# A change to a kernel

A Trainium2 kernel in raw Bass. Each change is traced through the code before it is run; then its result is given, and at the end why.

## The inputs

From the reference program:

~~~python
kernel_name = 'mk_lm_tower_d1_tok_ids2048_r4_2ecb7e'
~~~

The reference program's inputs, by name, type and shape:

~~~text
x: int32 [16, 128]
L0_tok_W: float32 [32000, 512]
L0_tok_delta_values: float32 [32768]
L0_tok_token_indices: int32 [64]
L0_attn_w_q: float32 [512, 512]
L0_attn_w_k: float32 [128, 512]
L0_attn_w_v: float32 [128, 512]
L0_attn_w_o: float32 [512, 512]
L0_ffn_gate_weight: float32 [64, 512]
L0_ffn_w_gate: float32 [64, 512, 192]
L0_ffn_w_up: float32 [64, 512, 192]
L0_ffn_w_down: float32 [64, 192, 512]
~~~

## The kernel

This version passes the check below. Parts that the changes do not touch are left out, as marked.

~~~python
from contextlib import ExitStack
import concourse.bass as bass
from concourse import mybir
P = 128
F32 = mybir.dt.float32
BF16 = mybir.dt.bfloat16
I32 = mybir.dt.int32
U32 = mybir.dt.uint32
ALU = mybir.AluOpType
ACT = mybir.ActivationFunctionType
X = mybir.AxisListType.X
EPS = 1e-5
MASK = float(2.0 ** 100)
FAR = float(2 ** 22)
SLOTS = 4
class Chain:
    def __init__(self, eng, sem):
        self.eng, self.sem, self.count = eng, sem, 0
    def mark(self, ins):
        ins.then_inc(self.sem, 1)
        self.count += 1
    def wait(self):
        self.eng.wait_ge(self.sem, self.count)
    def restart(self):
        self.wait()
        self.eng.sem_clear(self.sem)
        self.count = 0
def hold(eng, sem, value, held):
    eng.wait_ge(sem, value)
    eng.sem_inc(held, 1)
def dedup_moe_lm_tower(nc, x, tok_w, tok_delta, tok_idx, w_q, w_k, w_v, w_o, gate_w, w_gate, w_up, w_down, out):
    B, S = x.shape
    VOCAB, D = tok_w.shape
    NTRAIN = tok_idx.shape[0]
    KVD = w_k.shape[0]
    E, _, I = w_gate.shape
    TOPK = 8
    DH = 16
    H = D // DH
    G = KVD // DH
    R = H // G
    C = D // P
    IC, IP = 2, I // 2
    ROWS = B * S
    NCH = ROWS // P + 1
    HALVES = G // 4
    PAIRS = (ROWS * TOPK // P + E) // 2
    TILES = 2 * PAIRS + 8
    assert S == P and C == 4 and R == 4 and G == 8 and H * DH == D
    xn_dram = nc.dram_tensor("xn_rows", (ROWS + P, D), F32).ap()
    y_dram = nc.dram_tensor("y_rows", (ROWS + P, D), F32).ap()
    list_dram = nc.dram_tensor("expert_lists", (NCH * P * E, 2), I32).ap()
    list_rows = list_dram.rearrange("(c r e) t -> r c (e t)", r=P, e=E)
    with ExitStack() as ctx:
        def sb(name, shape, dt=F32):
            return ctx.enter_context(nc.sbuf_tensor(name, shape, dt))
        def sem(name):
            return ctx.enter_context(nc.semaphore(name))
        bank = [ctx.enter_context(nc.psum_tensor(f"bank{i}", [P, 512], F32)) for i in range(8)]
        ident = sb("ident", [P, P])
        earlier = sb("earlier", [P, P])
        earlier_b = sb("earlier_b", [P, P], BF16)
# ... lines 63 to 80 left out
        delta = sb("delta", [NTRAIN, D])
        ids_row_i = sb("ids_row_i", [P, ROWS], I32)
        ids_col_i = sb("ids_col_i", [P, B], I32)
        train_i = sb("train_i", [P, NTRAIN], I32)
# ... lines 85 to 111 left out
        valid_now = sb("valid_now", [P, 1])
        valid = sb("valid", [P, 1])
        trained = sb("trained", [P, P])
        trainedT = sb("trainedT", [NTRAIN, P])
        w_row = sb("w_row", [P, D])
        h = sb("h", [P, D])
        h_next = scratch[:, 0:D]
        xn1 = scratch[:, D:2 * D]
        xn1T = scratch[:, 2 * D:3 * D].rearrange("p (c t) -> p c t", c=C)
        stats = sb("stats", [P, 6])
        mv = sb("mv", [P, 2])
        minus_half = sb("minus_half", [P, 1])
        var_eps = sb("var_eps", [P, 1])
        rstd = sb("rstd", [P, 1])
        xn = sb("xn", [P, D])
        xnT = sb("xnT", [P, C, P])
        q_pad = sb("q_pad", [P, HALVES, R, 4, 32])
        k_pad = sb("k_pad", [P, HALVES, 4, 32])
        v_aug = sb("v_aug", [P, G, DH + 1])
        qT = sb("qT", [P, HALVES, R, P])
        kT = sb("kT", [P, HALVES, P])
        negmax = sb("negmax", [P, G, R])
        probs = sb("probs", [P, 2, R, P])
        probsT = sb("probsT", [P, 2, R, P])
        rden = sb("rden", [P, H])
        attn = sb("attn", [P, H, DH])
        h2 = sb("h2", [P, D])
        lmax = sb("lmax", [P, 1])
        lexp = sb("lexp", [P, E])
        lsum = sb("lsum", [P, 1])
        lrec = sb("lrec", [P, 1])
        score = sb("score", [P, E])
        top = sb("top", [P, TOPK])
        top_i = sb("top_i", [P, TOPK], U32)
        top_f = sb("top_f", [P, TOPK])
        topsum = sb("topsum", [P, 1])
        toprec = sb("toprec", [P, 1])
        is_e = sb("is_e", [P, TOPK, E])
        picked = sb("picked", [P, TOPK, E])
        mask = sb("mask", [P, E])
        mask_b = sb("mask_b", [P, E], BF16)
        rank = sb("rank", [P, E])
        taken = sb("taken", [P, E])
        rank_k = sb("rank_k", [P, TOPK])
# ... lines 156 to 200 left out
        reps_ready = sem("reps_ready")
        held = sem("held")
        dve_steps = sem("dve_steps")
        act_steps = sem("act_steps")
        pool_steps = sem("pool_steps")
        pick_ready = sem("pick_ready")
        rec_psum = sem("rec_psum")
        id_ready = sem("id_ready")
        row_gathered = sem("row_gathered")
        trained_ready = sem("trained_ready")
        trainedT_psum = sem("trainedT_psum")
        trainedT_ready = sem("trainedT_ready")
        delta_psum = sem("delta_psum")
        var_ready = sem("var_ready")
        rstd_ready = sem("rstd_ready")
        xn1_ready = sem("xn1_ready")
        xn1T_psum = sem("xn1T_psum")
        xn1T_ready = sem("xn1T_ready")
        q_psum = sem("q_psum")
        kv_psum = sem("kv_psum")
        q_ready = sem("q_ready")
        kv_ready = sem("kv_ready")
        h_ready = sem("h_ready")
        qkT_psum = sem("qkT_psum")
        qkT_ready = sem("qkT_ready")
        scores_psum = sem("scores_psum")
        max_ready = sem("max_ready")
        probs_ready = sem("probs_ready")
        probsT_psum = sem("probsT_psum")
        probsT_even = sem("probsT_even")
        probsT_odd = sem("probsT_odd")
        attn_psum = sem("attn_psum")
        attn_ready = sem("attn_ready")
        attnT_psum = sem("attnT_psum")
        attnT_ready = sem("attnT_ready")
        proj_psum = sem("proj_psum")
        xn2_ready = sem("xn2_ready")
        xn2T_psum = sem("xn2T_psum")
        xn2T_ready = sem("xn2T_ready")
        logits_psum = sem("logits_psum")
        lmax_ready = sem("lmax_ready")
        lexp_ready = sem("lexp_ready")
        mask_ready = sem("mask_ready")
        rank_psum = sem("rank_psum")
        list_ready = sem("list_ready")
# ... lines 246 to 277 left out
        PREP = 12
        block = ctx.enter_context(nc.Block())
        @block.sync
        def _(sp):
            sp.sem_inc(rows_stored, 16)
            sp.sem_inc(h2_stored, 16)
            sp.dma_start(ids_col_i[:, :], x.rearrange("b s -> s b"), allow_slow_non_contiguous=True).then_inc(ids_in, 16)
            sp.dma_start(ids_row_i[:, :], x.rearrange("(o b) s -> o (b s)", o=1).broadcast_to([P, ROWS])).then_inc(ids_in, 16)
            sp.dma_start(train_i[:, :], tok_idx.rearrange("(o n) -> o n", o=1).broadcast_to([P, NTRAIN])).then_inc(ids_in, 16)
            sp.dma_start(delta_nat[:, :, :], tok_delta.rearrange("(c p n) -> p c n", c=C, p=P)).then_inc(weights_in, 16)
# ... lines 288 to 298 left out
            def load_expert(e, s):
                sp.dma_start(wgu[:, s, 0, :], gate_v[e]).then_inc(slot_in[s], 16)
                sp.dma_start(wgu[:, s, 1, :], up_v[e]).then_inc(slot_in[s], 16)
                sp.dma_start(wdn[:, s, :], down_v[e]).then_inc(slot_in[s], 16)
            for s in range(SLOTS):
                load_expert(s, s)
            sp.wait_ge(ntiles_ready, 1)
            ntiles = sp.value_load(ntiles_i[0:1, 0:1], min_val=1, max_val=B)
            sp.wait_ge(pads_written, 48)
            with sp.Fori(0, ntiles) as n:
                sp.wait_ge(h2_ready, n + 1)
                sp.dma_start(y_dram[bass.ts(n, P), :], h2[:, :]).then_inc(h2_stored, 16)
                sp.wait_ge(xn2_ready, n + 1)
                sp.dma_start(xn_dram[bass.ts(n, P), :], xn[:, :]).then_inc(rows_stored, 16)
            def landed(turn, s):
                sp.wait_ge(slot_in[s], turn * 48)
                sp.sem_inc(expert_in, 1)
# ... lines 316 to 332 left out
        def _(pool):
# ... lines 334 to 336 left out
            iota = nc.gpsimd.iota
            kw = dict(allow_small_or_imprecise_dtypes=True)
            steps.mark(nc.gpsimd.memset(ones[:, :], 1.0))
            steps.mark(nc.gpsimd.memset(ones_b[:, :], 1.0))
# ... lines 341 to 354 left out
            steps.mark(iota(pad_list[:, :, 0], [[0, E]], base=ROWS, channel_multiplier=1))
            steps.mark(nc.gpsimd.affine_select(out=ident[:, :], in_=ones[:, :], compare_op=ALU.is_equal, fill=0.0,
                                               base=0, pattern=[[-1, P]], channel_multiplier=1))
            steps.mark(nc.gpsimd.affine_select(out=earlier[:, :], in_=ones[:, :], compare_op=ALU.is_gt, fill=0.0,
# ... lines 359 to 367 left out
            pool.wait_ge(ntiles_ready, 1)
            ntiles = pool.value_load(ntiles_i[0:1, 0:1], min_val=1, max_val=B)
            def gather_rows(t):
                hold(pool, id_ready, t + 1, held)
                nc.gpsimd.indirect_dma_start(w_row[:, :], None, tok_w, bass.IndirectOffsetOnAxis(ap=id_i[:, 0:1], axis=0),
                                             bounds_check=VOCAB - 1, oob_is_err=False).then_inc(row_gathered, 16)
            def inverse_root(k):
                pool.wait_ge(var_ready, k)
                nc.gpsimd.tensor_tensor(rstd[:, :], var_eps[:, :], minus_half[:, :], ALU.pow).then_inc(rstd_ready, 1)
            def scatter_lists(ks):
                for k in ks:
                    nc.gpsimd.indirect_dma_start(list_flat, bass.IndirectOffsetOnAxis(ap=dest[:, k:k + 1], axis=0),
                                                 list_rec[:, k, :], None, bounds_check=NCH * P * E - 1,
                                                 oob_is_err=False).then_inc(lists_scattered, 16)
            def lists_done(k):
                pool.wait_ge(lists_scattered, k * (16 * TOPK) + 16 * TOPK)
                pool.sem_inc(lists_free, 1)
            gather_rows(0)
            inverse_root(1)
            pool.wait_ge(pads_written, 48)
            with pool.Fori(0, ntiles) as n:
                gather_rows(n + 1)
                inverse_root(n * 2 + 2)
                hold(pool, list_ready, n + 1, held)
                scatter_lists(range(TOPK))
                lists_done(n)
                inverse_root(n * 2 + 3)
            hold(pool, list_ready, ntiles + 1, held)
            scatter_lists(range(TOPK))
            lists_done(ntiles)
            pool.dma_start(lists[:, :, :].rearrange("p (c e) t -> p c (e t)", c=NCH), list_rows).then_inc(in_turn, 16)
            pool.wait_ge(table_ready, 1)
            pairs = pool.value_load(tab_pairs[0:1, 0:1], min_val=1, max_val=PAIRS)
            hold(pool, rows_stored, ntiles * 16 + 16, held)
            hold(pool, h2_stored, ntiles * 16 + 16, held)
            pool.wait_ge(in_turn, 16)
            def column(g):
                return pool.value_load(tab_col[0:1, bass.ds(g, 1)], min_val=0, max_val=NCH * E - 1)
            def gather(g, u):
                c = column(g)
                steps.mark(nc.gpsimd.tensor_copy(gidx[u][:, :], lists[:, bass.ds(c, 1), 0]))
                steps.wait()
                nc.gpsimd.indirect_dma_start(xg[u].rearrange("p a c -> p (a c)"), None, xn_dram,
                                             bass.IndirectOffsetOnAxis(ap=gidx[u][:, 0:1], axis=0),
                                             bounds_check=ROWS + P - 1, oob_is_err=False).then_inc(xg_in[u], 16)
            def scatter(g, u):
                c = column(g)
                steps.mark(nc.gpsimd.tensor_copy(sidx[u][:, :], lists[:, bass.ds(c, 1), 0]))
                steps.wait()
                nc.gpsimd.indirect_dma_start(y_dram, bass.IndirectOffsetOnAxis(ap=sidx[u][:, 0:1], axis=0), y[u],
                                             None, bounds_check=ROWS + P - 1, oob_is_err=True,
                                             compute_op=ALU.add).then_inc(in_turn, 16)
            gather(0, 0)
# ... lines 421 to 425 left out
            with pool.Fori(0, pairs) as m:
                for u in range(2):
                    g = m * 2 + u
                    pool.wait_ge(xgT_psum, g + 2)
                    hold(pool, xg_in[1 - u], m * 16 + 16 + 16 * u, held)
                    gather(g + 3, 1 - u)
                    pool.wait_ge(y_ready, g + 3)
# ... lines 433 to 435 left out
                steps.restart()
            hold(pool, in_turn, pairs * 32 + 16, held)
            for u in range(2):
                hold(pool, xg_in[u], pairs * 16 + 32 - 16 * u, held)
            pool.wait_ge(reps_ready, 1)
            for b in range(B):
# ... lines 442 to 447 left out
        def _(act):
# ... lines 449 to 454 left out
            for i, o in enumerate(outs):
                act.wait_ge(prep_psum, i + 1)
                nc.scalar.copy(o, bank[i % 4][0:o.shape[0], 0:o.shape[1]]).then_inc(prep_out, 1)
            act.wait_ge(ntiles_ready, 1)
            ntiles = act.value_load(ntiles_i[0:1, 0:1], min_val=1, max_val=B)
            def embed_delta(t):
                act.wait_ge(trainedT_psum, t + 1)
                nc.scalar.copy(trainedT[:, :], bank[3][0:NTRAIN, 128:256]).then_inc(trainedT_ready, 1)
            def embed_transposed(t):
                act.wait_ge(xn1T_psum, t + 1)
                nc.scalar.copy(xn1T.rearrange("p c t -> p (c t)"), bank[3][:, :]).then_inc(xn1T_ready, 1)
            def queries(t):
                act.wait_ge(q_psum, t + 1)
                for f in range(HALVES):
                    last = nc.scalar.mul(q_pad[:, f, :, :, 0:DH], bank[2][:, f * 256:f * 256 + 256]
                                         .rearrange("p (i r d) -> p r i d", r=R, d=DH), DH ** -0.5)
                last.then_inc(q_ready, 1)
            def keys_values(t):
                act.wait_ge(kv_psum, t + 1)
                nc.scalar.mul(v_aug[:, :, 0:DH], bank[0][:, KVD:2 * KVD].rearrange("p (g d) -> p g d", d=DH), rec[:, 2:3])
                nc.scalar.mul(v_aug[:, :, DH], ones[:, 0:G], rec[:, 2:3])
                for f in range(HALVES):
                    last = nc.scalar.copy(k_pad[:, f, :, 0:DH], bank[0][:, f * 64:f * 64 + 64]
                                          .rearrange("p (i d) -> p i d", d=DH))
                last.then_inc(kv_ready, 1)
            def transposed_queries(t):
                act.wait_ge(qkT_psum, t + 1)
                nc.scalar.copy(kT[:, :, :].rearrange("p f t -> p (f t)"), bank[2][:, 0:2 * P])
                nc.scalar.copy(qT[:, 0, :, :].rearrange("p r t -> p (r t)"), bank[0][:, :]).then_inc(qkT_ready, 1)
                nc.scalar.copy(h[:, :], h_next).then_inc(h_ready, 1)
            def transposed_probs(n, g):
                act.wait_ge(probsT_psum, n * G + g + 1)
                nc.scalar.copy(probsT[:, 1, :, :].rearrange("p r t -> p (r t)"), bank[5][:, :]).then_inc(probsT_odd, 1)
            embed_delta(0)
            embed_transposed(0)
            queries(0)
            keys_values(0)
            transposed_queries(0)
            with act.Fori(0, ntiles) as n:
                for g in range(G):
                    act.wait_ge(max_ready, n * G + g + 1)
                    if g >= 2:
                        act.wait_ge(probsT_psum, n * G + g - 1)
                    for r in range(R):
                        last = nc.scalar.activation(probs[:, g % 2, r, :], bank[g % 3][:, r * P:(r + 1) * P], ACT.Exp,
                                                    bias=negmax[:, g, r:r + 1])
                    last.then_inc(probs_ready, 1)
                    if g == 0:
                        embed_delta(n + 1)
                    if g % 2 == 0 and g >= 2:
                        transposed_probs(n, g - 1)
                transposed_probs(n, G - 1)
                embed_transposed(n + 1)
                act.wait_ge(attnT_psum, n + 1)
                nc.scalar.copy(xnT[:, :, :].rearrange("p c t -> p (c t)"), bank[4][:, :]).then_inc(attnT_ready, 1)
                queries(n + 1)
                keys_values(n + 1)
                act.wait_ge(xn2T_psum, n + 1)
                nc.scalar.copy(xnT[:, :, :].rearrange("p c t -> p (c t)"), bank[4][:, :]).then_inc(xn2T_ready, 1)
                transposed_queries(n + 1)
                act.wait_ge(lmax_ready, n + 1)
                nc.scalar.activation(lexp[:, :], bank[5][:, 0:E], ACT.Exp, bias=lmax[:, 0:1],
                                     accum_out=lsum[:, 0:1]).then_inc(lexp_ready, 1)
            act.wait_ge(table_ready, 1)
            pairs = act.value_load(tab_pairs[0:1, 0:1], min_val=1, max_val=PAIRS)
            def transposed_rows(g, u):
                act.wait_ge(xgT_psum, g + 1)
                nc.scalar.copy(xgT[u].rearrange("p c t -> p (c t)"), bank[u][:, :]).then_inc(xgT_ready, 1)
            def silu_gate(g, u, after=True):
                if after:
                    act.wait_ge(hid_ready, g)
                act.wait_ge(gu_psum, g + 1)
                nc.scalar.activation(silu[:, :], bank[2 + u][:, 0:I], ACT.Silu).then_inc(silu_ready, 1)
# ... lines 528 to 536 left out
        def _(dve):
            steps = Chain(dve, dve_steps)
            dve.sem_inc(y_ready, 2)
            step, wait = steps.mark, steps.wait
            ts, tt, stt, red = (nc.vector.tensor_scalar, nc.vector.tensor_tensor, nc.vector.scalar_tensor_tensor,
                                nc.vector.tensor_reduce)
            dve.wait_ge(ids_in, 48)
            for raw, ids in ((ids_row_i, scratch), (ids_col_i, ids_col), (train_i, train)):
                step(ts(ids[:, :], raw[:, :], 0.0, float(VOCAB), ALU.is_lt, ALU.mult))
                wait()
                step(tt(ids[:, :], ids[:, :], raw[:, :], ALU.add))
                wait()
                if ids is not train:
                    step(ts(ids[:, :], ids[:, :], float(VOCAB - 1), 0.0, ALU.min, ALU.max))
                    wait()
            dve.wait_ge(consts, 1)
            same_v = same[:, :].rearrange("p (b j) -> p b j", b=B)
            ids_v = scratch[:, :].rearrange("p (b j) -> p b j", b=B)
            step(tt(same_v, ids_v, ids_col[:, :].unsqueeze(2).broadcast_to([P, B, S]), ALU.is_equal))
            wait()
            step(red(times[:, :], same_v, X, ALU.add))
            step(tt(ids_v, same_v, later[:, :].unsqueeze(1).broadcast_to([P, B, S]), ALU.mult))
            wait()
            step(nc.vector.tensor_copy(attrs[:, :, 2], times[:, :]))
            step(red(seen[:, :], ids_v, X, ALU.add))
            wait()
            ts(first[:, :], seen[:, :], 0.0, None, ALU.is_equal).then_inc(first_ready, 1)
            step(nc.vector.tensor_copy(ids_col_i[:, :], ids_col[:, :]))
            wait()
            step(ts(low[:, :], ids_col_i[:, :], 255, None, ALU.bitwise_and))
            step(ts(high[:, :], ids_col_i[:, :], 8, None, ALU.logical_shift_right))
            wait()
            step(nc.vector.tensor_copy(attrs[:, :, 0], high[:, :]))
            step(nc.vector.tensor_copy(attrs[:, :, 1], low[:, :]))
            step(ts(attrs[:, :, 3], col[:, 0:B], 1.0, None, ALU.add))
            dve.wait_ge(ranks_psum, 1)
            step(nc.vector.tensor_copy(rank_in_seq[:, :], bank[7][:, 0:B]))
            step(nc.vector.tensor_copy(distinct[:, :], bank[7][:, 64:64 + B]))
            step(nc.vector.memset(fill[:, 0:1], 0.0))
            wait()
            for b in range(B):
                step(ts(keep[:, b:b + 1], distinct[:, b:b + 1], fill[:, b:b + 1], float(P), ALU.add, ALU.is_le))
                wait()
                step(stt(out=fill[:, b + 1:b + 2], in0=fill[:, b:b + 1], scalar=keep[:, b:b + 1],
                         in1=distinct[:, b:b + 1], op0=ALU.mult, op1=ALU.add))
                wait()
            step(ts(keep[:, :], keep[:, :], -1.0, 1.0, ALU.mult, ALU.add))
            wait()
            step(nc.vector.tensor_tensor_scan(skips[:, :], keep[:, :], zeros[:, 0:B], 0.0, ALU.add, ALU.add))
            wait()
            ins = ts(ntiles_i[0:1, 0:1], skips[0:1, B - 1:B], 1.0, None, ALU.add)
            ins.then_inc(ntiles_ready, 1)
            step(stt(out=offset[:, :], in0=skips[:, :], scalar=float(P), in1=fill[:, 1:B + 1], op0=ALU.mult, op1=ALU.add))
            wait()
            step(tt(offset[:, :], offset[:, :], distinct[:, :], ALU.subtract))
            wait()
# ... lines 593 to 598 left out
            dve.wait_ge(ntiles_ready, 1)
            ntiles = dve.value_load(ntiles_i[0:1, 0:1], min_val=1, max_val=B)
            dve.wait_ge(prep_out, PREP)
            steps.restart()
            def pick_tokens(t):
                tt(pick[:, :, :], first_slot[:, :].unsqueeze(2).broadcast_to([P, B, P]),
                   col[:, 0:P].unsqueeze(1).broadcast_to([P, B, P]), ALU.is_equal).then_inc(pick_ready, 1)
                dve.wait_ge(pick_ready, t + 1)
                step(ts(first_slot[:, :], first_slot[:, :], -float(P), None, ALU.add))
            def embed_ids(t):
                dve.wait_ge(rec_psum, t + 1)
                step(nc.vector.tensor_copy(rec[:, :], bank[3][:, 0:4]))
                wait()
                step(stt(out=id_f[:, :], in0=rec[:, 0:1], scalar=256.0, in1=rec[:, 1:2], op0=ALU.mult, op1=ALU.add))
                wait()
                nc.vector.tensor_copy(id_i[:, :], id_f[:, :]).then_inc(id_ready, 1)
                ts(trained[:, 0:NTRAIN], train[:, :], id_f[:, 0:1], None, ALU.is_equal).then_inc(trained_ready, 1)
            def embed_sequences():
                step(ts(seq_is[:, :], col[:, 1:B + 1], rec[:, 3:4], None, ALU.is_equal))
                step(nc.vector.tensor_copy(valid_now[:, :], valid_next[:, :]))
                wait()
                step(ts(k_pad[:, :, :, DH:32].rearrange("p f i d -> p (f i) d"),
                        seq_is[:, :].unsqueeze(1).broadcast_to([P, G, B]), -1.0, None, ALU.add))
                step(ts(q_pad[:, :, :, :, DH:32].rearrange("p f r i d -> p (f r i) d"),
                        seq_is[:, :].unsqueeze(1).broadcast_to([P, H, B]), MASK, None, ALU.mult))
                step(ts(valid_next[:, :], rec[:, 2:3], 0.0, None, ALU.is_gt))
            def moments(src):
                step(nc.vector.bn_stats(stats[:, :], src))
                wait()
                step(nc.vector.bn_aggr(mv[:, :], stats[:, :]))
                wait()
                ts(var_eps[:, :], mv[:, 1:2], EPS, None, ALU.add).then_inc(var_ready, 1)
            def normalise(dst, src, k, ready):
                dve.wait_ge(rstd_ready, k)
                ts(dst, src, mv[:, 0:1], rstd[:, 0:1], ALU.subtract, ALU.mult).then_inc(ready, 1)
            def embed_rows(t):
                dve.wait_ge(row_gathered, t * 16 + 16)
                dve.wait_ge(delta_psum, t + 1)
                step(tt(h_next, w_row[:, :], bank[3][:, :], ALU.add))
                wait()
                moments(h_next)
            def transposed_queries(t):
                dve.wait_ge(qkT_psum, t + 1)
                nc.vector.tensor_copy(qT[:, 1, :, :].rearrange("p r t -> p (r t)"), bank[1][:, :]).then_inc(qkT_ready, 1)
            def route_mask(k):
                dve.wait_ge(lexp_ready, k + 1)
                step(nc.vector.reciprocal(lrec[:, :], lsum[:, :]))
                wait()
                step(ts(score[:, :], lexp[:, :], lrec[:, 0:1], None, ALU.mult))
                wait()
                step(nc.vector.max(top[:, :], score[:, :]))
                wait()
                step(nc.vector.max_index(top_i[:, :], top[:, :], score[:, :]))
                step(red(topsum[:, :], top[:, :], X, ALU.add))
                wait()
                step(nc.vector.reciprocal(toprec[:, :], topsum[:, :]))
                step(nc.vector.tensor_copy(top_f[:, :], top_i[:, :]))
                wait()
                step(tt(is_e[:, :, :], col[:, 0:E].unsqueeze(1).broadcast_to([P, TOPK, E]),
                        top_f[:, :].unsqueeze(2).broadcast_to([P, TOPK, E]), ALU.is_equal))
                wait()
                step(red(mask[:, :], is_e[:, :, :].rearrange("p k e -> p e k"), X, ALU.add))
                wait()
                ts(mask_b[:, :], mask[:, :], valid[:, 0:1], None, ALU.mult).then_inc(mask_ready, 1)
            def route_lists(k):
# ... lines 664 to 667 left out
                step(tt(picked[:, :, :], is_e[:, :, :], rank[:, :].unsqueeze(1).broadcast_to([P, TOPK, E]), ALU.mult))
                step(ts(far[:, :], valid[:, :], -FAR, FAR, ALU.mult, ALU.add))
                wait()
                step(red(rank_k[:, :], picked[:, :, :], X, ALU.add))
                wait()
                step(stt(out=dest_f[:, :], in0=rank_k[:, :], scalar=float(E), in1=top_f[:, :], op0=ALU.mult, op1=ALU.add))
                wait()
                dve.wait_ge(lists_free, k + 1)
                step(ts(dest[:, :], dest_f[:, :], far[:, 0:1], None, ALU.add))
                step(nc.vector.tensor_copy(list_rec[:, :, 0], my_slot[:, :].broadcast_to([P, TOPK])))
                step(ts(list_rec[:, :, 1].bitcast(F32), top[:, :], toprec[:, 0:1], None, ALU.mult))
                step(nc.vector.tensor_copy(valid[:, :], valid_now[:, :]))
                wait()
                ts(my_slot[:, :], my_slot[:, :], float(P), None, ALU.add).then_inc(list_ready, 1)
            pick_tokens(0)
            embed_ids(0)
            embed_sequences()
            pick_tokens(1)
            embed_rows(0)
            normalise(xn1, h_next, 1, xn1_ready)
            transposed_queries(0)
            dve.wait_ge(kv_ready, 1)
            embed_ids(1)
            steps.restart()
            with dve.Fori(0, ntiles) as n:
                def row_max(g):
                    dve.wait_ge(scores_psum, n * G + g + 1)
                    step(red(negmax[:, g, :], bank[g % 3][:, :].rearrange("p (r k) -> p r k", r=R), X, ALU.max))
                    wait()
                    ts(negmax[:, g, :], negmax[:, g, :], -1.0, None, ALU.mult).then_inc(max_ready, 1)
                for g in range(3):
                    row_max(g)
                embed_sequences()
                for g in range(G):
                    if g % 2 == 0:
                        dve.wait_ge(probsT_psum, n * G + g + 1)
                        nc.vector.tensor_copy(probsT[:, 0, :, :].rearrange("p r t -> p (r t)"),
                                              bank[4][:, :]).then_inc(probsT_even, 1)
                    if g + 3 < G:
                        row_max(g + 3)
                    if g == 0:
                        route_mask(n)
                    if g == 3:
                        route_lists(n)
                    if g == 4:
                        dve.wait_ge(h_ready, n + 1)
                        embed_rows(n + 1)
                    if g == 5:
                        normalise(xn1, h_next, n * 2 + 2, xn1_ready)
                dve.wait_ge(attn_psum, n + 1)
                for f in range(HALVES):
                    o = bank[6 + f][:, 0:16 * 17].rearrange("p (h d) -> p h d", d=17)
                    step(nc.vector.reciprocal(rden[:, f * 16:f * 16 + 16], o[:, :, DH]))
                wait()
                for f in range(HALVES):
                    o = bank[6 + f][:, 0:16 * 17].rearrange("p (h d) -> p h d", d=17)
                    last = tt(attn[:, f * 16:f * 16 + 16, :], o[:, :, 0:DH],
                              rden[:, f * 16:f * 16 + 16].unsqueeze(2).broadcast_to([P, 16, DH]), ALU.mult)
                last.then_inc(attn_ready, 1)
                pick_tokens(n + 2)
                dve.wait_ge(proj_psum, n + 1)
                dve.wait_ge(h2_stored, n * 16 + 16)
                tt(h2[:, :], h[:, :], bank[5][:, :], ALU.add).then_inc(h2_ready, 1)
                dve.wait_ge(h2_ready, n + 1)
                moments(h2[:, :])
                dve.wait_ge(rows_stored, n * 16 + 16)
                normalise(xn[:, :], h2[:, :], n * 2 + 3, xn2_ready)
                transposed_queries(n + 1)
                dve.wait_ge(kv_ready, n + 2)
                embed_ids(n + 2)
                dve.wait_ge(logits_psum, n + 1)
                step(red(lmax[:, :], bank[5][:, 0:E], X, ALU.max))
                wait()
                ts(lmax[:, :], lmax[:, :], -1.0, None, ALU.mult).then_inc(lmax_ready, 1)
                steps.restart()
            route_mask(ntiles)
            route_lists(ntiles)
            wait()
            dve.wait_ge(counts_psum, 1)
            step(nc.vector.tensor_copy(count_e[:, :], bank[0][0:E, 0:1]))
            wait()
            step(ts(more[:, :], tile_starts[0:E, :], count_e[:, 0:1], None, ALU.is_lt))
            wait()
            step(red(tiles_e[:, :], more[:, :], X, ALU.add))
            wait()
            ts(tiles_eb[:, :], tiles_e[:, :], 1.0, None, ALU.max).then_inc(tiles_ready, 1)
            dve.wait_ge(upto_psum, 1)
            step(nc.vector.tensor_copy(upto_e[:, :], bank[1][0:E, 0:1]))
# ... lines 756 to 784 left out
            def gate(g, u):
                c = dve.value_load(tab_col[0:1, bass.ds(g, 1)], min_val=0, max_val=NCH * E - 1)
                dve.wait_ge(silu_ready, g + 1)
                stt(out=hid[u][:, :, :].rearrange("p a c -> p (a c)"), in0=bank[2 + u][:, I:2 * I],
                    scalar=lists[:, bass.ds(c, 1), 1].bitcast(F32), in1=silu[:, :], op0=ALU.mult,
                    op1=ALU.mult).then_inc(hid_ready, 1)
# ... lines 791 to 804 left out
        def _(pe):
            mm, tr = nc.tensor.matmul, nc.tensor.transpose
            pe.wait_ge(consts, 1)
            groups = [[(delta_nat[:, c, :], NTRAIN, c * P) for c in range(C)]]
# ... lines 809 to 814 left out
            for i, pieces in enumerate(groups):
                if i >= 4:
                    pe.wait_ge(prep_out, i - 3)
                for src, rows, at in pieces:
                    k = src.shape[0]
                    last = tr(bank[i % 4][0:rows, at:at + k], src, ident[0:k, 0:k])
                last.then_inc(prep_psum, 1)
            pe.wait_ge(first_ready, 1)
            mm(bank[7][:, 0:B], earlier[:, :], first[:, :], start=True, stop=True)
            mm(bank[7][:, 64:64 + B], ones[:, :], first[:, :], start=True, stop=True).then_inc(ranks_psum, 1)
            pe.wait_ge(ntiles_ready, 1)
            ntiles = pe.value_load(ntiles_i[0:1, 0:1], min_val=1, max_val=B)
            pe.wait_ge(prep_out, PREP)
            def embed_records(t):
                pe.wait_ge(pick_ready, t + 1)
                for b in range(B):
                    last = mm(bank[3][:, 0:4], pick[:, b, :], attrs[:, b, :], start=(b == 0), stop=(b == B - 1))
                last.then_inc(rec_psum, 1)
            def embed_trained(t):
                pe.wait_ge(trained_ready, t + 1)
                tr(bank[3][:, 128:256], trained[:, :], ident[:, :]).then_inc(trainedT_psum, 1)
            def embed_delta(t):
                pe.wait_ge(trainedT_ready, t + 1)
                mm(bank[3][:, :], trainedT[:, :], delta[:, :], start=True, stop=True).then_inc(delta_psum, 1)
            def transpose_rows(src, dst):
                for c in range(C):
                    last = tr(dst[:, c * P:(c + 1) * P], src[:, c * P:(c + 1) * P], ident[:, :])
                return last
            def embed_transposed(t):
                pe.wait_ge(xn1_ready, t + 1)
                transpose_rows(xn1, bank[3]).then_inc(xn1T_psum, 1)
            def queries(t, chunks):
                if chunks[0] == 0:
                    pe.wait_ge(xn1T_ready, t + 1)
                for c in chunks:
                    last = mm(bank[2][:, :], xn1T[:, c, :], wqT[:, c, :], start=(c == 0), stop=(c == C - 1))
                if c == C - 1:
                    last.then_inc(q_psum, 1)
            def keys_values(t):
                for c in range(C):
                    last = mm(bank[0][:, 0:2 * KVD], xn1T[:, c, :], wkvT[:, c, :], start=(c == 0), stop=(c == C - 1))
                last.then_inc(kv_psum, 1)
            def transpose_queries(t):
                pe.wait_ge(q_ready, t + 1)
                pe.wait_ge(kv_ready, t + 1)
                for f in range(HALVES):
                    for r in range(R):
                        tr(bank[f][:, r * P:(r + 1) * P], q_pad[:, f, r, :, :].rearrange("p i d -> p (i d)"), ident[:, :])
                    last = tr(bank[2][:, f * P:(f + 1) * P], k_pad[:, f, :, :].rearrange("p i d -> p (i d)"), ident[:, :])
                last.then_inc(qkT_psum, 1)
            def list_ranks(k):
                pe.wait_ge(mask_ready, k + 1)
                mm(bank[7][:, 0:E], earlier_b[:, :], mask_b[:, :], start=True, stop=True)
                mm(bank[7][:, E:2 * E], ones_b[:, :], mask_b[:, :], start=True, stop=True).then_inc(rank_psum, 1)
            embed_records(0)
            embed_trained(0)
            embed_delta(0)
            embed_transposed(0)
            queries(0, range(C))
            keys_values(0)
            transpose_queries(0)
            embed_records(1)
            with pe.Fori(0, ntiles) as n:
                pe.wait_ge(qkT_ready, n * 2 + 2)
                def scores(g):
                    f, at = g // 4, g % 4 * 32
                    for r in range(R):
                        last = mm(bank[g % 3][:, r * P:(r + 1) * P], qT[at:at + 32, f, r, :], kT[at:at + 32, f, :],
                                  start=True, stop=True)
                    last.then_inc(scores_psum, 1)
                def transpose_probs(g):
                    pe.wait_ge(probs_ready, n * G + g + 1)
                    for r in range(R):
                        last = tr(bank[4 + g % 2][:, r * P:(r + 1) * P], probs[:, g % 2, r, :], ident[:, :])
                    last.then_inc(probsT_psum, 1)
                for g in range(3):
                    scores(g)
                embed_trained(n + 1)
                transpose_probs(0)
                for g in range(G):
                    if g + 3 < G:
                        scores(g + 3)
                    if g == 0:
                        embed_delta(n + 1)
                    if g + 1 < G:
                        transpose_probs(g + 1)
                    if g == 2:
                        list_ranks(n)
                    pe.wait_ge(probsT_odd if g % 2 else probsT_even, n * (G // 2) + g // 2 + 1)
                    for r in range(R):
                        hd = g % 4 * R + r
                        last = mm(bank[6 + g // 4][:, hd * 17:hd * 17 + 17], probsT[:, g % 2, r, :], v_aug[:, g, :],
                                  start=True, stop=True)
                    if g == 6:
                        embed_transposed(n + 1)
                last.then_inc(attn_psum, 1)
                queries(n + 1, (0, 1))
                pe.wait_ge(attn_ready, n + 1)
                transpose_rows(attn[:, :, :].rearrange("p h d -> p (h d)"), bank[4]).then_inc(attnT_psum, 1)
                queries(n + 1, (2,))
                pe.wait_ge(attnT_ready, n + 1)
                for c in range(C):
                    last = mm(bank[5][:, :], xnT[:, c, :], woT[:, c, :], start=(c == 0), stop=(c == C - 1))
                last.then_inc(proj_psum, 1)
                queries(n + 1, (3,))
                keys_values(n + 1)
                pe.wait_ge(xn2_ready, n + 1)
                transpose_rows(xn, bank[4]).then_inc(xn2T_psum, 1)
                transpose_queries(n + 1)
                embed_records(n + 2)
                pe.wait_ge(xn2T_ready, n + 1)
                for c in range(C):
                    last = mm(bank[5][:, 0:E], xnT[:, c, :], gwT[:, c, :], start=(c == 0), stop=(c == C - 1))
                last.then_inc(logits_psum, 1)
            list_ranks(ntiles)
            hold(pe, list_ready, ntiles + 1, held)
            hold(pe, qkT_ready, ntiles * 2 + 2, held)
            tr(bank[0][0:E, 0:P], taken[:, :], ident[:, :]).then_inc(counts_psum, 1)
            pe.wait_ge(tiles_ready, 1)
            mm(bank[1][0:E, 0:1], upto[0:E, 0:E], tiles_eb[:, :], start=True, stop=True).then_inc(upto_psum, 1)
            pe.wait_ge(past_ready, 1)
            mm(bank[2][0:1, 0:TILES], ones_b[0:E, 0:1], past[:, :], start=True, stop=True)
            mm(bank[3][0:1, 0:TILES], tiles_eb[:, :], past[:, :], start=True, stop=True)
            mm(bank[4][0:1, 0:1], ones_b[0:E, 0:1], tiles_eb[:, :], start=True, stop=True)
            mm(bank[5][0:1, 0:E], tiles_eb[:, :], upto[0:E, 0:E], start=True, stop=True).then_inc(table_psum, 1)
            pe.wait_ge(chosen_ready, 1)
            for b in range(B):
                last = mm(bank[6][:, b:b + 1], same[:, b * S:(b + 1) * S], chosen[:, b:b + 1], start=True, stop=True)
            last.then_inc(reps_psum, 1)
            pe.wait_ge(table_ready, 1)
            pairs = pe.value_load(tab_pairs[0:1, 0:1], min_val=1, max_val=PAIRS)
            def transpose_gathered(g, u, turn):
                pe.wait_ge(xg_in[u], turn * 16)
                for c in range(C):
                    last = tr(bank[u][:, c * P:(c + 1) * P], xg[u][:, :, c], ident[:, :])
                last.then_inc(xgT_psum, 1)
            def gate_up(g, u):
                slot = pe.value_load(tab_slot[0:1, bass.ds(g, 1)], min_val=0, max_val=SLOTS - 1)
                need = pe.value_load(tab_exp[0:1, bass.ds(g, 1)], min_val=1, max_val=E)
                pe.wait_ge(expert_in, need)
                pe.wait_ge(xgT_ready, g + 1)
                for c in range(C):
                    last = mm(bank[2 + u][:, 0:2 * I], xgT[u][:, c, :],
                              wgu[:, bass.ds(slot, 1), :, c * I:(c + 1) * I].rearrange("p o w i -> p (o w) i"),
                              start=(c == 0), stop=(c == C - 1))
                last.then_inc(gu_psum, 1)
# ... lines 961 to 963 left out
            with pe.Fori(0, pairs) as m:
                for u in range(2):
                    g = m * 2 + u
                    pe.wait_ge(hid_ready, g + 1)
                    for c in range(IC):
                        last = tr(bank[4 + u][0:IP, c * P:(c + 1) * P], hid[u][:, :, c], ident[:, :])
                    last.then_inc(hidT_psum, 1)
                    gate_up(g + 1, 1 - u)
# ... lines 972 to 975 left out
                    for c in range(IC):
                        last = mm(bank[6 + u][:, :], hidT[u][:, c, :],
                                  wdn[:, bass.ds(slot, 1), c * D:(c + 1) * D].rearrange("p o n -> p (o n)"),
                                  start=(c == 0), stop=(c == IC - 1))
                    last.then_inc(y_psum, 1)
_INS = ['x', 'L0_tok_W', 'L0_tok_delta_values', 'L0_tok_token_indices', 'L0_attn_w_q', 'L0_attn_w_k', 'L0_attn_w_v',
        'L0_attn_w_o', 'L0_ffn_gate_weight', 'L0_ffn_w_gate', 'L0_ffn_w_up', 'L0_ffn_w_down']
_OUTS = [((16, 128, 512), 'float32')]
build = dedup_moe_lm_tower
def kernel(**inputs):
# ... lines 986 to 991 left out
    for name in _INS:
        a = _np.ascontiguousarray(inputs[name])
        arrays[f"in_{name}_dram"] = a
        args.append(nc.dram_tensor(f"in_{name}_dram", a.shape, _mybir.dt.from_np(a.dtype), kind="ExternalInput").ap())
    for i, (shape, dtype) in enumerate(_OUTS):
        dt = _mybir.dt.from_np(_np.dtype(dtype))
        args.append(nc.dram_tensor(f"out_{i}_dram", shape, dt, kind="ExternalOutput").ap())
# ... lines 999 to 1002 left out
~~~

## The check

Each version is built for the chip and then run in the instruction-level simulator with its race detector on. The run must end, and the outputs must be finite and agree with the reference within bounds. A version can fail by a data race, a semaphore race, a deadlock, NaN or inf, wrong values, a read of memory that it has not written, or a refusal by the build. The simulator fills memory that was never written with NaN and refuses most reads of bytes that still belong to an earlier tile.

## Change 1, to the kernel above

~~~diff
--- before.py
+++ after.py
@@ -129,10 +129,10 @@
         k_pad = sb("k_pad", [P, HALVES, 4, 32])
         v_aug = sb("v_aug", [P, G, DH + 1])
         qT = sb("qT", [P, HALVES, R, P])
-        kT = sb("kT", [P, HALVES, P])
-        negmax = sb("negmax", [P, G, R])
-        probs = sb("probs", [P, 2, R, P])
-        probsT = sb("probsT", [P, 2, R, P])
+        kT = ids_row_i[:, 0:HALVES * 4 * P].bitcast(F32).rearrange("p (f i t) -> p f i t", f=HALVES, i=4)
+        negmax = sb("negmax", [P, G, 4])
+        probs = sb("probs", [P, 2, 4, P])
+        probsT = sb("probsT", [P, 2, 4, P])
         rden = sb("rden", [P, H])
         attn = sb("attn", [P, H, DH])
         h2 = sb("h2", [P, D])
@@ -222,7 +222,8 @@
         kv_ready = sem("kv_ready")
         h_ready = sem("h_ready")
         qkT_psum = sem("qkT_psum")
-        qkT_ready = sem("qkT_ready")
+        qT_ready = sem("qT_ready")
+        kT_ready = sem("kT_ready")
         scores_psum = sem("scores_psum")
         max_ready = sem("max_ready")
         probs_ready = sem("probs_ready")
@@ -479,8 +480,8 @@
                 last.then_inc(kv_ready, 1)
             def transposed_queries(t):
                 act.wait_ge(qkT_psum, t + 1)
-                nc.scalar.copy(kT[:, :, :].rearrange("p f t -> p (f t)"), bank[2][:, 0:2 * P])
-                nc.scalar.copy(qT[:, 0, :, :].rearrange("p r t -> p (r t)"), bank[0][:, :]).then_inc(qkT_ready, 1)
+                for f in range(HALVES):
+                    nc.scalar.copy(qT[:, f, :, :].rearrange("p r t -> p (r t)"), bank[f][:, :]).then_inc(qT_ready, 1)
                 nc.scalar.copy(h[:, :], h_next).then_inc(h_ready, 1)
             def transposed_probs(n, g):
                 act.wait_ge(probsT_psum, n * G + g + 1)
@@ -495,9 +496,9 @@
                     act.wait_ge(max_ready, n * G + g + 1)
                     if g >= 2:
                         act.wait_ge(probsT_psum, n * G + g - 1)
-                    for r in range(R):
-                        last = nc.scalar.activation(probs[:, g % 2, r, :], bank[g % 3][:, r * P:(r + 1) * P], ACT.Exp,
-                                                    bias=negmax[:, g, r:r + 1])
+                    for i in range(4):
+                        last = nc.scalar.activation(probs[:, g % 2, i, :], bank[g % 3][:, i * P:(i + 1) * P], ACT.Exp,
+                                                    bias=negmax[:, g, i:i + 1])
                     last.then_inc(probs_ready, 1)
                     if g == 0:
                         embed_delta(n + 1)
@@ -569,6 +570,7 @@
             step(nc.vector.tensor_copy(attrs[:, :, 0], high[:, :]))
             step(nc.vector.tensor_copy(attrs[:, :, 1], low[:, :]))
             step(ts(attrs[:, :, 3], col[:, 0:B], 1.0, None, ALU.add))
+            step(nc.vector.memset(kT, 0.0))
             dve.wait_ge(ranks_psum, 1)
             step(nc.vector.tensor_copy(rank_in_seq[:, :], bank[7][:, 0:B]))
             step(nc.vector.tensor_copy(distinct[:, :], bank[7][:, 64:64 + B]))
@@ -637,9 +639,13 @@
                 step(tt(h_next, w_row[:, :], bank[3][:, :], ALU.add))
                 wait()
                 moments(h_next)
-            def transposed_queries(t):
+            def transposed_keys(t):
                 dve.wait_ge(qkT_psum, t + 1)
-                nc.vector.tensor_copy(qT[:, 1, :, :].rearrange("p r t -> p (r t)"), bank[1][:, :]).then_inc(qkT_ready, 1)
+                for f in range(HALVES):
+                    for i in range(4):
+                        last = nc.vector.tensor_copy(kT[i * 32:i * 32 + 32, f, i, :],
+                                                     bank[2][i * 32:i * 32 + 32, f * P:(f + 1) * P])
+                    last.then_inc(kT_ready, 1)
             def route_mask(k):
                 dve.wait_ge(lexp_ready, k + 1)
                 step(nc.vector.reciprocal(lrec[:, :], lsum[:, :]))
@@ -685,14 +691,14 @@
             pick_tokens(1)
             embed_rows(0)
             normalise(xn1, h_next, 1, xn1_ready)
-            transposed_queries(0)
+            transposed_keys(0)
             dve.wait_ge(kv_ready, 1)
             embed_ids(1)
             steps.restart()
             with dve.Fori(0, ntiles) as n:
                 def row_max(g):
                     dve.wait_ge(scores_psum, n * G + g + 1)
-                    step(red(negmax[:, g, :], bank[g % 3][:, :].rearrange("p (r k) -> p r k", r=R), X, ALU.max))
+                    step(red(negmax[:, g, :], bank[g % 3][:, :].rearrange("p (i k) -> p i k", i=4), X, ALU.max))
                     wait()
                     ts(negmax[:, g, :], negmax[:, g, :], -1.0, None, ALU.mult).then_inc(max_ready, 1)
                 for g in range(3):
@@ -732,7 +738,7 @@
                 moments(h2[:, :])
                 dve.wait_ge(rows_stored, n * 16 + 16)
                 normalise(xn[:, :], h2[:, :], n * 2 + 3, xn2_ready)
-                transposed_queries(n + 1)
+                transposed_keys(n + 1)
                 dve.wait_ge(kv_ready, n + 2)
                 embed_ids(n + 2)
                 dve.wait_ge(logits_psum, n + 1)
@@ -875,17 +881,16 @@
             transpose_queries(0)
             embed_records(1)
             with pe.Fori(0, ntiles) as n:
-                pe.wait_ge(qkT_ready, n * 2 + 2)
+                pe.wait_ge(qT_ready, n * 2 + 2)
+                pe.wait_ge(kT_ready, n * 2 + 2)
                 def scores(g):
-                    f, at = g // 4, g % 4 * 32
-                    for r in range(R):
-                        last = mm(bank[g % 3][:, r * P:(r + 1) * P], qT[at:at + 32, f, r, :], kT[at:at + 32, f, :],
-                                  start=True, stop=True)
-                    last.then_inc(scores_psum, 1)
+                    f, r = g // R, g % R
+                    mm(bank[g % 3][:, :], qT[:, f, r, :], kT[:, f, :, :].rearrange("p i t -> p (i t)"),
+                       start=True, stop=True).then_inc(scores_psum, 1)
                 def transpose_probs(g):
                     pe.wait_ge(probs_ready, n * G + g + 1)
-                    for r in range(R):
-                        last = tr(bank[4 + g % 2][:, r * P:(r + 1) * P], probs[:, g % 2, r, :], ident[:, :])
+                    for i in range(4):
+                        last = tr(bank[4 + g % 2][:, i * P:(i + 1) * P], probs[:, g % 2, i, :], ident[:, :])
                     last.then_inc(probsT_psum, 1)
                 for g in range(3):
                     scores(g)
@@ -901,9 +906,10 @@
                     if g == 2:
                         list_ranks(n)
                     pe.wait_ge(probsT_odd if g % 2 else probsT_even, n * (G // 2) + g // 2 + 1)
-                    for r in range(R):
-                        hd = g % 4 * R + r
-                        last = mm(bank[6 + g // 4][:, hd * 17:hd * 17 + 17], probsT[:, g % 2, r, :], v_aug[:, g, :],
+                    f, r = g // R, g % R
+                    for i in range(4):
+                        hd = i * R + r
+                        last = mm(bank[6 + f][:, hd * 17:hd * 17 + 17], probsT[:, g % 2, i, :], v_aug[:, f * 4 + i, :],
                                   start=True, stop=True)
                     if g == 6:
                         embed_transposed(n + 1)
@@ -928,7 +934,7 @@
                 last.then_inc(logits_psum, 1)
             list_ranks(ntiles)
             hold(pe, list_ready, ntiles + 1, held)
-            hold(pe, qkT_ready, ntiles * 2 + 2, held)
+            hold(pe, qT_ready, ntiles * 2 + 2, held)
             tr(bank[0][0:E, 0:P], taken[:, :], ident[:, :]).then_inc(counts_psum, 1)
             pe.wait_ge(tiles_ready, 1)
             mm(bank[1][0:E, 0:1], upto[0:E, 0:E], tiles_eb[:, :], start=True, stop=True).then_inc(upto_psum, 1)
~~~

### Trace

1. The hunks, in order.
 - Buffers: `kT` is no longer an `sb` buffer. It becomes an F32 view of `ids_row_i[:, 0:1024]`, shaped [P, 2, 4, 128]. `negmax`, `probs` and `probsT` keep their sizes (R is 4).
 - Semaphores: `qkT_ready` is split into `qT_ready` and `kT_ready`.
 - ACT `transposed_queries`: two copies, bank[0] and bank[1], into `qT`, each incrementing `qT_ready`.
 - ACT exp: `r` is renamed `i`, same shapes.
 - DVE setup: new `step(nc.vector.memset(kT, 0.0))`.
 - DVE `transposed_keys` replaces its `transposed_queries`: eight 32-partition copies from bank[2] into diagonal blocks of `kT`, with one `kT_ready` increment per half.
 - DVE `row_max`: rename only. Two call sites are renamed.
 - PE loop top: two waits. `scores(g)`: one 128-deep, 512-wide matmul. `transpose_probs`: rename.
 - PE attention: new head and value indices.
 - PE tail: the hold is on `qT_ready` only.

2. Is the view legal? ROWS = 16·128 = 2048, and 2·4·128 = 1024 columns fit in it. I32 and F32 are both 4 bytes. The result is an access pattern with partition dim 0. `kT[i * 32:i * 32 + 32, f, i, :]` selects partitions by dim 0, and the later dims stay within the row: the highest element is 1·512 + 3·128 + 127 = 1023. `kT[:, f, :, :]` flattens to 512 contiguous elements. `bitcast` on a slice already occurs in `list_rec[:, :, 1].bitcast(F32)`. SBUF use falls by the old 1 KiB buffer.

3. Who else uses the bytes of `ids_row_i`? They are written by the `sp.dma_start(ids_row_i...)` load. DVE waits `dve.wait_ge(ids_in, 48)`, which is all three loads at 16 each. The printed readers are the first pass of the `raw, ids` loop: a `ts` and a `tt`, each followed by `wait()`. After that DVE works on `scratch`. The memset comes many waits later, so no printed reader remains. An alias in the left-out declarations cannot be seen and is not assumed.

4. Do the zeros land before the diagonal copies and before PE reads? The memset is a marked step. The next `wait()`, after `fill[:, 0:1]`, covers it, and so does `steps.restart()` ahead of the tile loop. `transposed_keys(0)` runs later on DVE, and PE reads `kT` only after `kT_ready`, so the memset is transitively ordered. The copies rewrite only the diagonal blocks, so the zeros outside them survive every trip. No part of `kT` is read unwritten: off-diagonal blocks come from the memset, diagonal ones from the copies.

5. Is the copy legal for the engine? Source and destination both start at partition 0, 32, 64 or 96, in the same quadrant. Each copy has one PSUM input and an SBUF output in F32. There are no two SBUF inputs. Legal.

6. Semaphore counts. ACT adds 2 to `qT_ready` per t, and DVE adds 2 to `kT_ready` per t. Before trip n = 0, t = 0 gives 2 and 2, and PE waits for 0·2+2 = 2. In trip 7, t = 0..7 gives 16, and PE waits for 16. In the last trip, ntiles−1, the wait is 2·ntiles. Can a later increment meet an earlier wait? Increments for t+1 need `qkT_psum` ≥ t+2, which PE posts only after passing trip t's wait. Each semaphore has one incrementing engine, so the old mix of two engines is gone.

7. Only the fourth copy of each half increments `kT_ready`. Does it cover the first three? The Trainium skill on PSUM says that the ScalarE/VectorE/GpSimdE queues are strict FIFO and that an engine-attached update fires on completion. That states queue order, so the completion question is better settled by this kernel's own dependence on DVE order: `attn` is written by two `tt`s, with `last.then_inc(attn_ready, 1)` on the second only. The simulator accepts that form on this engine, and the new copies have the same form.

8. PSUM hazards on banks 0 to 2. `transpose_queries(n+1)` writes banks 0, 1 and 2 after `q_ready` (bank 2 read) and `kv_ready` (bank 0 read). Bank 1 was last filled by scores(7), since 7 % 3 = 1. Its exp finished before `probs_ready`, which `transpose_probs(7)` awaited. ACT then reads banks 0 and 1 and DVE reads bank 2, so the two readers never share a bank. PE meanwhile works in banks 3 and 5. The next writes, scores(0..2), follow both waits at the loop top, so bank 2 is protected by `kT_ready` and banks 0 and 1 by `qT_ready`.

9. Overwriting `kT` and `qT` while PE reads them? Both writers wait on `qkT_psum` ≥ n+2, posted by a PE instruction after all eight score matmuls of trip n. The skill's TensorE page says matmuls start and complete in program order. Closed.

10. Numerics of `scores(g)`, with f = g // 4 and r = g % 4. `qT[:, f, r, :]` holds partition (i, d), since `q_pad` is [HALVES, R, 4, 32]. Column block i of `kT` is nonzero only on partitions 32i..32i+31, so block i is q(i, r)·k(i), the former 32-row product plus exact zeros. For g = 5: f = 1, r = 1, and block 2 is group 6, query 1. The MASK columns (2^100) meet either seq_is−1 in their own block or a finite zero, so no NaN arises. The width of 512 F32 is one bank, as in `queries`.

11. Attention output: `hd = i * R + r`, bank 6+f, value group f·4+i. For g = 5, i = 2: hd = 9, bank 7, group 6. The old code at g = 6, r = 1 had hd = 2·4+1 = 9, bank 7, group 6. The same place. Over r = 0..3 and i = 0..3 all sixteen heads of a half are written. `negmax[:, g, i]`, the exp bias and `probsT[:, g % 2, i, :]` use one consistent index.

12. Does bank 7 still get freed for g = 4? `list_ranks(n)` writes it at g = 2 and DVE consumes it in `route_lists` (partly left out) at g = 3. The g = 4 matmuls wait for `probsT_even`, which DVE issues after that. The halves still switch at g = 4, so the order is unchanged. `v_aug` is still last read before `attn_psum`, and ACT rewrites it after `attnT_psum`.

13. Score bank reuse: scores(g+3) writes bank g % 3 after `transpose_probs(g)` awaited exp(g), which itself awaited `max_ready` from DVE. For g = 4, scores(7) goes to bank 1, free after exp(4). Closed.

14. The tail: the hold on `kT` has gone. DVE's last bank[2] read in the tile loop is `transposed_keys(ntiles)`. PE writes bank[2] only after `hold(pe, list_ready, ntiles + 1, held)` and `past_ready`. The list increment comes from DVE in `route_lists(ntiles)`, after the loop and thus behind the copies in the DVE queue. Banks 0 and 1 are covered by the `qT_ready` hold at 2·ntiles+2, equal to all ACT increments. The unconsumed last `kT_ready` count harms nothing: `id_ready` also ends one above its last wait (ntiles+2 against ntiles+1).

15. Deadlock: DVE `transposed_keys(n+1)` and ACT `transposed_queries(n+1)` sit where their predecessors sat and wait on the same `qkT_psum`. PE waits at the next loop top, after `embed_records` and the logits, whose inputs do not need either semaphore. DVE's copies do not depend on that wait, so there is no cycle.

16. Weighing: no fault was found in the printed lines. The riskiest new access is the `kT` view over `ids_row_i`, closed by the memset's place after the waited id loop and by `pe.wait_ge(kT_ready, n * 2 + 2)`. What remains open is an unseen alias of `ids_row_i`. The forecast is a pass.

Verdict before the run: it passes the check (chance of passing: 88 in 100).

### Result

The version passed the check.

## Why change 1 passed

A near version failed with a data race:

~~~text
PsumBankConflict: PSUM bank conflict (core 0): PE WRITE(bank1) and the earlier Activation READ(bank1) both use PSUM bank 1, partitions 0-31, and nothing orders them: the earlier instruction is Activation instruction #22 and engine PE is only synchronized with Activation instructions through #21.
Prior Instruction I-768 : ACT TensorCopy out=[dt.float32@qT_set+512:[[1024, 128], [1, 512]]] in=[dt.float32@bank1_set:[[512, 128], [1, 512]]]  update:S[qT_ready]++1
[cut]
~~~

From that version to this one:

~~~diff
--- before.py
+++ after.py
@@ -699,5 +699,5 @@
                 def row_max(g):
                     dve.wait_ge(scores_psum, n * G + g + 1)
-                    step(red(negmax[:, g, :], bank[g % 3][:, :].rearrange("p (r k) -> p r k", r=R), X, ALU.max))
+                    step(red(negmax[:, g, :], bank[g % 3][:, :].rearrange("p (i k) -> p i k", i=4), X, ALU.max))
                     wait()
                     ts(negmax[:, g, :], negmax[:, g, :], -1.0, None, ALU.mult).then_inc(max_ready, 1)
@@ -882,8 +882,8 @@
             embed_records(1)
             with pe.Fori(0, ntiles) as n:
+                pe.wait_ge(qT_ready, n * 2 + 2)
+                pe.wait_ge(kT_ready, n * 2 + 2)
                 def scores(g):
                     f, r = g // R, g % R
-                    pe.wait_ge(qT_ready, n * 2 + f + 1)
-                    pe.wait_ge(kT_ready, n * 2 + f + 1)
                     mm(bank[g % 3][:, :], qT[:, f, r, :], kT[:, f, :, :].rearrange("p i t -> p (i t)"),
                        start=True, stop=True).then_inc(scores_psum, 1)
~~~

The place most likely to break is the reuse of banks 0 to 2 at the top of each tile. ACT copies bank 0 and then bank 1 into `qT`, one `qT_ready` increment each, while DVE copies bank 2 into `kT`. PE then overwrites all three banks with `scores(0)` to `scores(2)`. The lines that keep this right are `pe.wait_ge(qT_ready, n * 2 + 2)` and its `kT_ready` twin, placed before any score matmul.

The near version waited inside `scores(g)` for `n * 2 + f + 1`. For g = 0 to 2, f is 0, so on the first trip the wait was for 1: only the bank 0 copy. `scores(1)` then wrote bank 1 while the second ACT copy could still be reading it. The message names that pair: the PE write of bank 1, and the ACT copy from bank 1 to `qT_set+512` that increments `qT_ready`, with PE synchronized one ACT instruction short. The operand was ready, but the destination bank was not free.

The deciding rule is in the Trainium skill's PSUM page: two engines must not be in one bank and quadrant at once. The message applies it to bank 1, partitions 0-31. By the same count, bank 2 could be met by `scores(2)` before the second half's key copies; not run.

On a chip. No chip run of this version is shown, and a pass in the simulator leaves that open.

The trace in hindsight. The forecast was right. Step 8 decided it: it ties banks 0 and 1 to `qT_ready` and bank 2 to `kT_ready` at the loop top, the protection the near version lacked. Recounts of step 6 (2 on the first trip, 16 in trip 7) and of step 11 (hd 9, bank 7, group 6) agree with the code. Step 7 rests on the passing kernel's `attn` form rather than on a stated completion rule. Steps 3 and 12 lean on left-out lines: a possible alias of `ids_row_i`, and part of `route_lists`. The pass settles these doubts for the simulator only.

To carry over. When a wait is split by half so that a matmul starts once its operands are ready, check also that the PSUM bank it writes has been drained: here half 0's scores overwrite the banks that still hold half 1's transposes.
